# Order of the Vector engine's work inside the per-group edge pipeline step

A Trainium2 kernel in raw Bass, reviewed for correctness before it was run.

## The reference

~~~python
import numpy as np
import jax
import jax.numpy as jnp
def _softmax(x, axis=-1):
    return jax.nn.softmax(x, axis=axis)
def _gelu(x):
    return jax.nn.gelu(x, approximate=True)
def _silu(x):
    return jax.nn.silu(x)
def _sigmoid(x):
    return jax.nn.sigmoid(x)
def _layernorm(x, axis=-1, eps=1e-05):
    m = jnp.mean(x, axis=axis, keepdims=True)
    v = jnp.var(x, axis=axis, keepdims=True)
    return (x - m) / jnp.sqrt(v + eps)
def _scatter_add(tgt, idx, src, axis=0):
    return tgt.at[idx].add(src)
def _segment_sum(src, seg, n):
    return jax.ops.segment_sum(src, seg, n)
kernel_name = 'mk_gnn_resnorm_d1_gnn_r8_ed59f7'
def setup_inputs(seed: int=0):
    np.random.seed(seed)
    _w = jnp.asarray
    def _rec_inputs():
        import jax
        import jax.numpy as jnp
        _gk = jax.random.key(seed)
        x = -0.0006008 + 1.001 * jax.random.normal(jax.random.fold_in(_gk, 1), (6250, 128), jnp.float32)
        src = jax.random.randint(jax.random.fold_in(_gk, 2), (200000,), 0, 6250, jnp.int32)
        dst = jnp.minimum((6250 * jax.random.uniform(jax.random.fold_in(_gk, 3), (200000,)) ** 2.0).astype(jnp.int32), 49999)
        _o = jnp.argsort(dst, stable=True)
        src = src[_o]
        dst = dst[_o]
        edge_attr_20 = jax.random.uniform(jax.random.fold_in(_gk, 12), (200000, 20), jnp.float32, 0.0, 1)
        edge_weight = jax.random.uniform(jax.random.fold_in(_gk, 13), (200000,), jnp.float32, 0.0, 0.999998)
        return (x, src, dst, edge_attr_20, edge_weight)
    x, src, dst, edge_attr_20, edge_weight = _rec_inputs()
    def _L0_gnn_setup():
        import jax, jax.numpy as jnp
        import numpy as np
        N_ATOMS = 2500
        N_EDGES = 80000
        N_BASIS = 128
        N_RBF = 20
        N_FILT = 128
        def ssp(v):
            return jax.nn.softplus(v) - jnp.log(2.0).astype(v.dtype)
        key = jax.random.key(seed)
        ks = jax.random.split(key, 16)
        s = lambda fan_in: 1.0 / np.sqrt(fan_in)
        return {'x': jax.random.normal(ks[0], (N_ATOMS, N_BASIS), dtype=jnp.float32), 'f_ij': jax.random.uniform(ks[1], (N_EDGES, N_RBF), dtype=jnp.float32), 'rcut_ij': jax.random.uniform(ks[2], (N_EDGES,), dtype=jnp.float32), 'idx_i': jax.random.randint(ks[3], (N_EDGES,), 0, N_ATOMS), 'idx_j': jax.random.randint(ks[4], (N_EDGES,), 0, N_ATOMS), 'W_in2f': jax.random.normal(ks[5], (N_BASIS, N_FILT), dtype=jnp.float32) * s(N_BASIS), 'W_filt1': jax.random.normal(ks[6], (N_RBF, N_FILT), dtype=jnp.float32) * s(N_RBF), 'b_filt1': jnp.zeros((N_FILT,), dtype=jnp.float32), 'W_filt2': jax.random.normal(ks[7], (N_FILT, N_FILT), dtype=jnp.float32) * s(N_FILT), 'b_filt2': jnp.zeros((N_FILT,), dtype=jnp.float32), 'W_out1': jax.random.normal(ks[8], (N_FILT, N_BASIS), dtype=jnp.float32) * s(N_FILT), 'b_out1': jnp.zeros((N_BASIS,), dtype=jnp.float32), 'W_out2': jax.random.normal(ks[9], (N_BASIS, N_BASIS), dtype=jnp.float32) * s(N_BASIS), 'b_out2': jnp.zeros((N_BASIS,), dtype=jnp.float32)}
    _L0_gnn_all = _L0_gnn_setup()
    _L0_gnn_in = {k: v for k, v in _L0_gnn_all.items() if k in ('W_in2f', 'W_filt1', 'b_filt1', 'W_filt2', 'b_filt2', 'W_out1', 'b_out1', 'W_out2', 'b_out2')}
    del _L0_gnn_all
    return {'x': x, 'src': src, 'dst': dst, 'edge_attr_20': edge_attr_20, 'edge_weight': edge_weight, 'L0_gnn_W_in2f': _L0_gnn_in['W_in2f'], 'L0_gnn_W_filt1': _L0_gnn_in['W_filt1'], 'L0_gnn_b_filt1': _L0_gnn_in['b_filt1'], 'L0_gnn_W_filt2': _L0_gnn_in['W_filt2'], 'L0_gnn_b_filt2': _L0_gnn_in['b_filt2'], 'L0_gnn_W_out1': _L0_gnn_in['W_out1'], 'L0_gnn_b_out1': _L0_gnn_in['b_out1'], 'L0_gnn_W_out2': _L0_gnn_in['W_out2'], 'L0_gnn_b_out2': _L0_gnn_in['b_out2']}
def reference(x, src, dst, edge_attr_20, edge_weight, L0_gnn_W_in2f, L0_gnn_W_filt1, L0_gnn_b_filt1, L0_gnn_W_filt2, L0_gnn_b_filt2, L0_gnn_W_out1, L0_gnn_b_out1, L0_gnn_W_out2, L0_gnn_b_out2):
    import jax
    import jax.numpy as jnp
    def _L0_gnn_ref(x, f_ij, rcut_ij, idx_i, idx_j, W_in2f, W_filt1, b_filt1, W_filt2, b_filt2, W_out1, b_out1, W_out2, b_out2):
        import jax, jax.numpy as jnp
        import numpy as np
        N_ATOMS = 2500
        N_EDGES = 80000
        N_BASIS = 128
        N_RBF = 20
        N_FILT = 128
        def ssp(v):
            return jax.nn.softplus(v) - jnp.log(2.0).astype(v.dtype)
        n_atoms = x.shape[0]
        h = x @ W_in2f
        Wij = ssp(f_ij @ W_filt1 + b_filt1) @ W_filt2 + b_filt2
        Wij = Wij * rcut_ij[:, None]
        x_ij = h[idx_j] * Wij
        agg = jax.ops.segment_sum(x_ij, idx_i, num_segments=n_atoms)
        out = ssp(agg @ W_out1 + b_out1) @ W_out2 + b_out2
        return out
    x = _layernorm(x + _L0_gnn_ref(x, edge_attr_20, edge_weight, src, dst, L0_gnn_W_in2f, L0_gnn_W_filt1, L0_gnn_b_filt1, L0_gnn_W_filt2, L0_gnn_b_filt2, L0_gnn_W_out1, L0_gnn_b_out1, L0_gnn_W_out2, L0_gnn_b_out2), axis=-1)
    return x
_drawn_inputs = setup_inputs
def setup_inputs(seed=0):
    import zlib
    import numpy as np
    out = dict(_drawn_inputs(seed))
    spreads = {'L0_gnn_b_filt1': (0.0, 0.1),
     'L0_gnn_b_filt2': (0.0, 0.1),
     'L0_gnn_b_out1': (0.0, 0.1),
     'L0_gnn_b_out2': (0.0, 0.1)}
    factors = {}
    for name, (base, spread) in spreads.items():
        noise = np.random.default_rng([zlib.crc32(name.encode()), seed]).standard_normal(out[name].shape)
        drawn = base * np.exp(spread * noise) if base else spread * noise
        out[name] = jnp.asarray(drawn.astype(out[name].dtype))
    for name, factor in factors.items():
        out[name] = (out[name] * factor).astype(out[name].dtype)
    return out
~~~

## The kernel before

This version passed the check below.

Parts that the change does not touch are left out, as marked.

~~~python
import math
from contextlib import ExitStack
import concourse.bass as bass
import numpy as np
from concourse import mybir
from concourse.alu_op_type import AluOpType as ALU
P = 128
NODES, DIM, RBF = 6250, 128, 20
EDGES = 200000
TILES = 4
GROUP = TILES * P
GROUPS = -(-EDGES // GROUP)
GROUPS += GROUPS % 2
EDGES_PAD = GROUPS * GROUP
CHUNK = 4 * P
FULL_CHUNKS = NODES // CHUNK
NODE_ROWS = -(-NODES // P) * P
TABLE_ROWS = NODE_ROWS + P
WINDOW_ROWS = TABLE_ROWS
LAST_H = WINDOW_ROWS - FULL_CHUNKS * CHUNK
LAST_OUT = NODE_ROWS - FULL_CHUNKS * CHUNK
PAD_SRC = NODES
GROUP_PARTS = 98
PER_PART = GROUPS // GROUP_PARTS
COLS = 13
LN2 = math.log(2.0)
EXP_MAX = 2.0 ** 60
EPS = 1e-5
BIAS_ROWS = 96
FILL = 3
PAIRS = (GROUPS - 2 - FILL) // 2
# ... lines 32 to 34 left out
ACT = mybir.ActivationFunctionType
AX_X = mybir.AxisListType.X
# ... lines 37 to 44 left out
def plus(g, n):
    return g[0], g[1] + n
def exists(g):
    return not isinstance(g[0], int) or 0 <= g[1] < GROUPS
def build(nc, t):
    with ExitStack() as ctx:
        def sb(name, shape, dt):
            return ctx.enter_context(nc.sbuf_tensor(name, shape, dt))
        def sem(name):
            return ctx.enter_context(nc.semaphore(name))
        def dram(name, shape, dt):
            return nc.dram_tensor(name, shape, dt, kind="Internal").ap()
# ... lines 57 to 128 left out
        pre_psum = ctx.enter_context(nc.psum_tensor("pre_psum", [P, 2, GROUP], F32))
        filter_psum = ctx.enter_context(nc.psum_tensor("filter_psum", [P, 2, GROUP], F32))
        gather_psum = ctx.enter_context(nc.psum_tensor("gather_psum", [P, 2, GROUP], F32))
        total_psum = ctx.enter_context(nc.psum_tensor("total_psum", [P, 2, GROUP], F32))
# ... lines 133 to 188 left out
        def _(sp):
# ... lines 190 to 244 left out
            def step_narrow(i):
                g = plus(i, 2)
                b = g[1] % 2
                if exists(g):
                    previous(sp, pick_done, g, after)
                    load_features(g)
# ... lines 251 to 254 left out
                    sp.dma_start(window[:, b, :, :], h_parts[bass.ds(start, P), :].rearrange("n (k d) -> n k d", k=3)
                                 ).then_inc(window_loaded[b], 16)
                if exists(plus(i, 1)):
                    load_src(plus(i, 1))
            def step_general(i):
                g = plus(i, 2)
                b = g[1] % 2
                if exists(g):
                    load_features(g)
                    if not isinstance(g[0], int) or g[1] >= 2:
                        sp.wait_ge(rows_gathered[b], 64 * g[0] + 64 * (g[1] // 2))
                    sp.dma_start(dst_i[:, b, :], t["dst_cols"][:, bass.ds(number(g) * TILES, TILES)]
                                 ).then_inc(dst_b_loaded[b], 16)
                if exists(plus(i, 1)):
                    load_src(plus(i, 1))
            with sp.If(is_narrow):
# ... lines 271 to 295 left out
        def _(pool):
# ... lines 297 to 336 left out
            def step_narrow(i):
                if exists(plus(i, -1)):
                    scatter(plus(i, -1))
            def step_general(i):
                if exists(plus(i, 1)):
                    gather(plus(i, 1))
                if exists(plus(i, -1)):
                    scatter(plus(i, -1))
            pool.wait_ge(tables_zeroed, 16 * TILES)
# ... lines 346 to 359 left out
        def _(act):
# ... lines 361 to 372 left out
            act.preload_act_table_set("natural_log_exp_and_others")
            def split_h(c, tiles):
                b = c[1] % 2
                act.wait_ge(h_mm, after(c))
                previous(act, h_stored[b], c, landed)
                act.activation(h_out[:, b, 0:tiles, 0, :],
                               pre_psum[:, b, 0:tiles * DIM].rearrange("p (t d) -> p t d", d=DIM), ACT.Copy
                               ).then_inc(h_hi, 1)
                act.wait_ge(h_left, after(c))
                act.activation(h_out[:, b, 0:tiles, 1, :], h_rest[:, b, 0:tiles, :], ACT.Copy).then_inc(h_mid, 1)
            run_chunks(act, split_h, LAST_H)
            act.wait_ge(consts_loaded, 16 * 9)
            act.wait_ge(consts_made, 7)
            act.wait_ge(flag_made, 1)
            is_narrow = act.value_load(narrow[0:1, 0:1], min_val=0, max_val=1)
            act.wait_ge(cols_made, 4)
            def exponential(g):
                b = g[1] % 2
                act.wait_ge(pre_done, after(g))
                previous(act, hidden_done, g, after)
                act.activation(soft[:, b, :], pre_psum[:, b, :], ACT.Exp, bias=b_f1[:, 0:1]).then_inc(exp_done, 1)
            def columns(g):
                b = g[1] % 2
                previous(act, message_done, g, after)
                act.activation(cols[:, b, :], edge_cols[:, bass.ds(number(g), 1), :].rearrange("p a c -> p (a c)"),
                               ACT.Copy).then_inc(cols_done, 1)
            def logarithm(g):
                b = g[1] % 2
                act.wait_ge(clamp_done, after(g))
                act.activation(soft[:, b, :], soft[:, b, :], ACT.Ln, bias=1.0).then_inc(ln_done, 1)
            def copy_total(g):
                b = g[1] % 2
                act.wait_ge(total_mm_done, after(g))
                for k in range(TILES):
                    previous(act, table_added[k], g, scattered)
                act.activation(total[:, b, :], total_psum[:, b, :], ACT.Copy).then_inc(total_done, 1)
            def copy_h_dst(g):
                b = g[1] % 2
                act.wait_ge(gather_done, after(g))
                previous(act, message_done, g, after)
                act.activation(h_dst[:, b, :], gather_psum[:, b, :], ACT.Copy).then_inc(h_dst_done, 1)
            def step(i, narrow_form):
                if exists(plus(i, 1)):
                    columns(plus(i, 1))
                    exponential(plus(i, 1))
                    logarithm(plus(i, 1))
                if exists(plus(i, -1)):
                    copy_total(plus(i, -1))
                if narrow_form and exists(plus(i, 1)):
                    copy_h_dst(plus(i, 1))
            with act.If(is_narrow):
                run_groups(act, lambda i: step(i, True))
            with act.Else():
                run_groups(act, lambda i: step(i, False))
            def chunk(c, tiles):
                b, n = c[1] % 2, tiles * P
                act.wait_ge(e_agg_t, after(c))
                previous(act, e_pre, c, after)
                act.activation(agg_t[:, b, 0:n], filter_psum[:, b, 0:n], ACT.Copy).then_inc(e_agg_sb, 1)
                act.wait_ge(e_pre, after(c))
                previous(act, e_hidden, c, after)
                act.activation(soft[:, b, 0:n], pre_psum[:, b, 0:n], ACT.Exp, bias=b_o1[:, 0:1]).then_inc(e_exp, 1)
                act.wait_ge(e_clamp, after(c))
                act.activation(soft[:, b, 0:n], soft[:, b, 0:n], ACT.Ln, bias=1.0).then_inc(e_ln, 1)
                act.wait_ge(e_row, after(c))
                act.activation(rows[:, bass.ds(number(c) * CHUNK, n)], y_rows[:, b, 0:n], ACT.Copy).then_inc(e_kept, 1)
            run_chunks(act, chunk, LAST_OUT)
            act.wait_ge(e_moments, FULL_CHUNKS + 1)
            act.activation(deviation[:, :], mean_var[:, :, 1], ACT.Sqrt, bias=eps_col[:, 0:1]).then_inc(e_dev, 1)
        @block.vector
        def _(dve):
            dve.wait_ge(dst_loaded, 16)
            dve.tensor_reduce(dst_low[:, :], dst_g[:, :, :], AX_X, ALU.min).then_inc(spans_made, 1)
            dve.tensor_reduce(dst_high[:, :], dst_g[:, :, :], AX_X, ALU.max).then_inc(dve_step, 1)
            dve.wait_ge(spans_made, 1)
            dve.wait_ge(dve_step, 1)
            dve.tensor_tensor(dst_spread[:, :], dst_high[:, :], dst_low[:, :], ALU.subtract).then_inc(spans_made, 1)
            dve.tensor_copy(dst_g16[:, :], dst_g[:, :, :].rearrange("p g e -> p (g e)")).then_inc(dst16_made, 1)
            dve.wait_ge(src_loaded, 16)
            dve.tensor_copy(src_g16[:, :], src_g[:, :, :].rearrange("p g e -> p (g e)")).then_inc(src16_made, 1)
            dve.memset(rows[:, :], 0.0).then_inc(zeros_made, 1)
            def per_tile(a, b):
                return edge_cols[:, :, a:b]
            def grouped(x):
                return x.rearrange("p (g k) -> p g k", k=TILES)
            dve.wait_ge(cols_loaded, 32)
            dve.wait_ge(consts_made, 7)
            dve.tensor_copy(per_tile(0, 4), grouped(src_i[:, :])).then_inc(cols_made, 1)
            dve.tensor_copy(per_tile(4, 8), grouped(weight_c[:, :])).then_inc(cols_made, 1)
            dve.tensor_scalar(per_tile(8, 12), grouped(src_i[:, :]), -1.0, spare_row[:, 0:1], ALU.mult, ALU.add
                              ).then_inc(cols_made, 1)
            dve.wait_ge(consts_loaded, 16 * 9)
            dve.wait_ge(bias_mm, 1)
            dve.tensor_tensor(bias_tmp[:, 0, 0, :], total_psum[:, 0, 0:DIM], b_f2[:, :], ALU.add).then_inc(dve_step, 1)
            dve.tensor_tensor(bias_tmp[:, 1, 0, :], total_psum[:, 0, DIM:2 * DIM], b_o2[:, :], ALU.add
                              ).then_inc(dve_step, 1)
            steps = 3
            for part in range(3):
                dve.wait_ge(dve_step, steps)
                dve.tensor_copy(bias_hi[:, :, part, :], bias_tmp[:, :, part, :]).then_inc(dve_step, 1)
                steps += 1
                if part < 2:
                    dve.wait_ge(dve_step, steps)
                    dve.tensor_tensor(bias_tmp[:, :, part + 1, :], bias_tmp[:, :, part, :], bias_hi[:, :, part, :],
                                      ALU.subtract).then_inc(dve_step, 1)
                    steps += 1
            dve.memset(bias_f[:, :, :], 0.0).then_inc(dve_step, 1)
            dve.memset(bias_o[:, :, :], 0.0).then_inc(dve_step, 1)
            dve.wait_ge(dve_step, steps + 2)
            for which, dest in enumerate((bias_f, bias_o)):
                for part in range(3):
                    q = 32 * part
                    dve.tensor_copy(dest[q:q + 1, :, :], bias_hi[q:q + 1, which:which + 1, part, :]
                                    .to_broadcast([1, TILES, DIM])).then_inc(bias_made, 1)
            def split_h(c, tiles):
                b = c[1] % 2
                dve.wait_ge(h_hi, after(c))
                previous(dve, h_mid, c, after)
                dve.tensor_tensor(h_rest[:, b, 0:tiles, :],
                                  pre_psum[:, b, 0:tiles * DIM].rearrange("p (t d) -> p t d", d=DIM),
                                  h_out[:, b, 0:tiles, 0, :], ALU.subtract).then_inc(h_left, 1)
                dve.wait_ge(h_mid, after(c))
                dve.wait_ge(h_left, after(c))
                dve.tensor_tensor(h_out[:, b, 0:tiles, 2, :], h_rest[:, b, 0:tiles, :], h_out[:, b, 0:tiles, 1, :],
                                  ALU.subtract).then_inc(h_lo, 1)
            dve.wait_ge(spans_loaded, 32)
            dve.tensor_scalar(edge_cols[:, :, 12], base_all[:, :], row_id[:, 0:1], None, ALU.add).then_inc(cols_made, 1)
            dve.tensor_copy(base_i[:, :], base_all[0:1, :]).then_inc(dve_step, 1)
            dve.tensor_reduce(widest[:, :], spread_row[:, :], AX_X, ALU.max).then_inc(dve_step, 1)
            dve.wait_ge(dve_step, steps + 4)
            dve.tensor_scalar(narrow[:, :], widest[:, :], float(P) - 0.5, None, ALU.is_lt).then_inc(flag_made, 1)
            run_chunks(dve, split_h, LAST_H)
            dve.wait_ge(flag_made, 1)
            is_narrow = dve.value_load(narrow[0:1, 0:1], min_val=0, max_val=1)
            dve.wait_ge(cols_made, 4)
            def compare_src(g):
                b = g[1] % 2
                dve.wait_ge(cols_done, after(g))
                dve.wait_ge(src_b_loaded[b], landed(g))
                previous(dve, total_mm_done, g, after)
                for k in range(TILES):
                    tile = slice(k * P, (k + 1) * P)
                    last = dve.scalar_tensor_tensor(same[:, b, tile], src_b[:, b, tile], cols[:, b, k:k + 1],
                                                    earlier[:, :], ALU.is_equal, ALU.mult,
                                                    accum_out=n_same[:, b, k:k + 1])
                last.then_inc(same_done, 1)
            def compare_dst(g):
                b = g[1] % 2
                dve.wait_ge(cols_done, after(g))
                dve.wait_ge(dst_b_loaded[b], landed(g))
                previous(dve, gather_done, g, after)
                dve.tensor_scalar(pick[:, b, :], dst_b[:, b, :], cols[:, b, 12:13], None, ALU.is_equal
                                  ).then_inc(pick_done, 1)
            def move_repeated(g):
                b = g[1] % 2
                dve.wait_ge(same_done, after(g))
                dve.scalar_tensor_tensor(moved[:, b, :], n_same[:, b, :], 1.5, cols[:, b, 8:12],
                                         ALU.is_gt, ALU.mult).then_inc(moved_done, 1)
            def make_index(g):
                b = g[1] % 2
                dve.wait_ge(moved_done, after(g))
                for k in range(TILES):
                    previous(dve, table_added[k], g, scattered)
                dve.tensor_tensor(index[:, b, :], moved[:, b, :], cols[:, b, 0:4], ALU.add).then_inc(index_done, 1)
            def clamp(g):
                b = g[1] % 2
                dve.wait_ge(exp_done, after(g))
                dve.tensor_scalar(soft[:, b, :], soft[:, b, :], EXP_MAX, None, ALU.min).then_inc(clamp_done, 1)
            def finish_hidden(g):
                b = g[1] % 2
                dve.wait_ge(ln_done, after(g))
                previous(dve, filter_done, g, after)
                dve.scalar_tensor_tensor(hidden[:, b, :], pre_psum[:, b, :], b_f1[:, 0:1], soft[:, b, :],
                                         ALU.add, ALU.max).then_inc(hidden_done, 1)
            def sum_parts(g):
                b = g[1] % 2
                dve.wait_ge(rows_gathered[b], 64 * g[0] + 64 * (g[1] // 2 + 1))
                h3 = h_dst[:, b, :].rearrange("p (k d) -> p k d", d=DIM)
                dve.tensor_tensor(h3, h_rows[:, b, :, 0, :], h_rows[:, b, :, 1, :], ALU.add).then_inc(h_sum_step, 1)
                dve.wait_ge(h_sum_step, after(g))
                dve.tensor_tensor(h3, h3, h_rows[:, b, :, 2, :], ALU.add).then_inc(h_dst_done, 1)
            def multiply(g):
                b = g[1] % 2
                dve.wait_ge(filter_done, after(g))
                dve.wait_ge(h_dst_done, after(g))
                previous(dve, total_mm_done, g, after)
                for k in range(TILES):
                    d = slice(k * DIM, (k + 1) * DIM)
                    last = dve.scalar_tensor_tensor(message[:, b, d], filter_psum[:, b, d], cols[:, b, 4 + k:5 + k],
                                                    h_dst[:, b, d], ALU.mult, ALU.mult)
                last.then_inc(message_done, 1)
            def step(i, narrow_form):
                if exists(i):
                    compare_src(i)
                if exists(plus(i, 1)) and narrow_form:
                    compare_dst(plus(i, 1))
                if exists(i):
                    move_repeated(i)
                if exists(plus(i, 1)):
                    clamp(plus(i, 1))
                if exists(i):
                    make_index(i)
                    if not narrow_form:
                        sum_parts(i)
                    multiply(i)
                if exists(plus(i, 1)):
                    finish_hidden(plus(i, 1))
            with dve.If(is_narrow):
                run_groups(dve, lambda i: step(i, True))
            with dve.Else():
                run_groups(dve, lambda i: step(i, False))
            def chunk(c, tiles):
                b, n, first = c[1] % 2, tiles * P, number(c) * 4
                dve.wait_ge(parts_loaded[b], 80 * c[0] + 80 * (c[1] // 2 + 1))
                previous(dve, e_agg_t, c, after)
                dve.tensor_tensor(half_sum[:, b, 1, 0:n], parts[:, b, 2, 0:n], parts[:, b, 3, 0:n], ALU.add
                                  ).then_inc(e_half_b, 1)
                dve.wait_ge(e_exp, after(c))
                dve.tensor_scalar(soft[:, b, 0:n], soft[:, b, 0:n], EXP_MAX, None, ALU.min).then_inc(e_clamp, 1)
                dve.wait_ge(e_ln, after(c))
                previous(dve, e_out, c, after)
                dve.scalar_tensor_tensor(hidden[:, b, 0:n], pre_psum[:, b, 0:n], b_o1[:, 0:1], soft[:, b, 0:n],
                                         ALU.add, ALU.max).then_inc(e_hidden, 1)
                dve.wait_ge(e_out, after(c))
                previous(dve, e_kept, c, after)
                dve.tensor_tensor(y_rows[:, b, 0:n], total_psum[:, b, 0:n], x_rows[:, b, 0:n], ALU.add
                                  ).then_inc(e_row, 1)
                dve.wait_ge(e_row, after(c))
                for k in range(tiles):
                    last = dve.bn_stats(stats[:, b, k, :], y_rows[:, b, k * DIM:(k + 1) * DIM])
                last.then_inc(e_stats, 1)
                dve.wait_ge(flag_made, 1)
                dve.wait_ge(e_stats, after(c))
                for k in range(tiles):
                    last = dve.bn_aggr(chunk_mean_var[:, b, k, :], stats[:, b, k, :])
                last.then_inc(e_aggr, 1)
                dve.wait_ge(e_aggr, after(c))
                dve.tensor_copy(mean_var[:, bass.ds(first, tiles), :], chunk_mean_var[:, b, 0:tiles, :]
                                ).then_inc(e_moments, 1)
            run_chunks(dve, chunk, LAST_OUT)
            dve.wait_ge(e_kept, FULL_CHUNKS + 1)
            dve.wait_ge(e_dev, 1)
            dve.reciprocal(inv_dev[:, :], deviation[:, :]).then_inc(e_inv, 1)
            dve.wait_ge(e_inv, 1)
            dve.wait_ge(e_moments, FULL_CHUNKS + 1)
            for k in range(NODE_ROWS // P):
                d = slice(k * DIM, (k + 1) * DIM)
                dve.tensor_scalar(rows[:, d], rows[:, d], mean_var[:, k, 0:1], inv_dev[:, k:k + 1],
                                  ALU.subtract, ALU.mult).then_inc(e_norm, 1)
        @block.tensor
        def _(pe):
            pe.wait_ge(consts_loaded, 16 * 9)
            pe.wait_ge(consts_made, 7)
            pe.matmul(total_psum[:, 0, 0:DIM], minus_ln2[:, :], w_f2[:, :], start=True, stop=True)
            pe.matmul(total_psum[:, 0, DIM:2 * DIM], minus_ln2[:, :], w_o2[:, :], start=True, stop=True
                      ).then_inc(bias_mm, 1)
            def node_features(c, tiles):
                b = c[1] % 2
                pe.wait_ge(x_t_loaded[b], landed(c))
                previous(pe, h_left, c, after)
                x3 = x_t[:, b, 0:tiles * P].rearrange("d (p k) -> d k p", k=tiles)
                for k in range(tiles):
                    last = pe.matmul(pre_psum[:, b, k * DIM:(k + 1) * DIM], x3[:, k, :], w_in[:, :],
                                     start=True, stop=True)
                last.then_inc(h_mm, 1)
            run_chunks(pe, node_features, LAST_H)
            pe.wait_ge(bias_made, 6)
            pe.wait_ge(h_left, FULL_CHUNKS + 1)
            pe.wait_ge(flag_made, 1)
            is_narrow = pe.value_load(narrow[0:1, 0:1], min_val=0, max_val=1)
            def first_layer(g):
                b = g[1] % 2
                pe.wait_ge(f_loaded[b], landed(g))
                previous(pe, hidden_done, g, after)
                pe.matmul(pre_psum[:, b, :], w_f1[:, :], f_t[:, b, :], start=True, stop=True).then_inc(pre_done, 1)
            def second_layer(g):
                b = g[1] % 2
                pe.wait_ge(hidden_done, after(g))
                previous(pe, message_done, g, after)
                pe.matmul(filter_psum[:, b, :], ones_bias[:, :], bias_f[:, :, :].rearrange("q k d -> q (k d)"),
                          start=True, stop=False)
                for k in range(TILES):
                    d = slice(k * DIM, (k + 1) * DIM)
                    last = pe.matmul(filter_psum[:, b, d], hidden[:, b, k * P:(k + 1) * P], w_f2[:, :],
                                     start=False, stop=(k == TILES - 1))
                last.then_inc(filter_done, 1)
            def sum_repeated(g):
                b = g[1] % 2
                pe.wait_ge(message_done, after(g))
                pe.wait_ge(same_done, after(g))
                previous(pe, total_done, g, after)
                for k in range(TILES):
                    d = slice(k * DIM, (k + 1) * DIM)
                    last = pe.matmul(total_psum[:, b, d], same[:, b, k * P:(k + 1) * P], message[:, b, d],
                                     start=True, stop=True)
                last.then_inc(total_mm_done, 1)
            def gather(g):
                b = g[1] % 2
                pe.wait_ge(pick_done, after(g))
                pe.wait_ge(window_loaded[b], landed(g))
                previous(pe, h_dst_done, g, after)
                for k in range(TILES):
                    for part in range(3):
                        last = pe.matmul(gather_psum[:, b, k * DIM:(k + 1) * DIM], pick[:, b, k * P:(k + 1) * P],
                                         window[:, b, part, :], start=(part == 0), stop=(part == 2))
                last.then_inc(gather_done, 1)
            def step(i, narrow_form):
                if exists(plus(i, 1)):
                    first_layer(plus(i, 1))
                if exists(i):
                    second_layer(i)
                if exists(plus(i, -1)):
                    sum_repeated(plus(i, -1))
                if narrow_form and exists(plus(i, 1)):
                    gather(plus(i, 1))
            with pe.If(is_narrow):
                run_groups(pe, lambda i: step(i, True))
            with pe.Else():
                run_groups(pe, lambda i: step(i, False))
            pe.wait_ge(total_done, GROUPS)
            pe.wait_ge(message_done, GROUPS)
            def chunk(c, tiles):
                b, n = c[1] % 2, tiles * P
                pe.wait_ge(e_half_a, after(c))
                pe.wait_ge(e_half_b, after(c))
                previous(pe, e_agg_sb, c, after)
                for k in range(tiles):
                    d = slice(k * DIM, (k + 1) * DIM)
                    for s in range(2):
                        last = pe.matmul(filter_psum[:, b, d], half_sum[:, b, s, d], ident[:, :],
                                         start=(s == 0), stop=(s == 1))
                last.then_inc(e_agg_t, 1)
                pe.wait_ge(e_agg_sb, after(c))
                previous(pe, e_hidden, c, after)
                pe.matmul(pre_psum[:, b, 0:n], w_o1[:, :], agg_t[:, b, 0:n], start=True, stop=True).then_inc(e_pre, 1)
                pe.wait_ge(e_hidden, after(c))
                previous(pe, e_row, c, after)
                pe.matmul(total_psum[:, b, 0:n], ones_bias[:, :],
                          bias_o[:, 0:tiles, :].rearrange("q k d -> q (k d)"), start=True, stop=False)
                for k in range(tiles):
                    d = slice(k * DIM, (k + 1) * DIM)
                    last = pe.matmul(total_psum[:, b, d], hidden[:, b, k * P:(k + 1) * P], w_o2[:, :],
                                     start=False, stop=(k == tiles - 1))
                last.then_inc(e_out, 1)
            run_chunks(pe, chunk, LAST_OUT)
def kernel(x, src, dst, edge_attr_20, edge_weight, L0_gnn_W_in2f, L0_gnn_W_filt1, L0_gnn_b_filt1, L0_gnn_W_filt2,
           L0_gnn_b_filt2, L0_gnn_W_out1, L0_gnn_b_out1, L0_gnn_W_out2, L0_gnn_b_out2):
    import concourse.bacc as bacc
    from concourse.bass_utils import run_bass_kernel_spmd
    extra = EDGES_PAD - EDGES
    src_p = np.concatenate([np.asarray(src), np.full(extra, PAD_SRC, np.int32)])
    dst_p = np.pad(np.asarray(dst), (0, extra), mode="edge")
    def columns(a):
        return np.ascontiguousarray(a.reshape(GROUPS * TILES, P).T)
    def filled(a, n):
        return np.pad(np.asarray(a), ((0, n - a.shape[0]), (0, 0)))
    arrays = {
        "x": filled(x, NODE_ROWS),
        "x_t": np.ascontiguousarray(filled(x, WINDOW_ROWS).T),
        "f_t": np.ascontiguousarray(filled(edge_attr_20, EDGES_PAD).T),
        "src": src_p,
        "dst": dst_p,
        "src_cols": columns(src_p),
        "dst_cols": columns(dst_p),
        "weight_cols": columns(np.pad(np.asarray(edge_weight), (0, extra))),
        "w_in": L0_gnn_W_in2f, "w_f1": L0_gnn_W_filt1, "b_f1": L0_gnn_b_filt1,
        "w_f2": L0_gnn_W_filt2, "b_f2": L0_gnn_b_filt2, "w_o1": L0_gnn_W_out1,
        "b_o1": L0_gnn_b_out1, "w_o2": L0_gnn_W_out2, "b_o2": L0_gnn_b_out2,
    }
    arrays = {f"in_{n}": np.ascontiguousarray(a) for n, a in arrays.items()}
    nc = bacc.Bacc("TRN2", target_bir_lowering=False, num_devices=1)
    t = {n[3:]: nc.dram_tensor(n, a.shape, mybir.dt.from_np(a.dtype), kind="ExternalInput").ap()
         for n, a in arrays.items()}
    t["out"] = nc.dram_tensor("out", (NODES, DIM), F32, kind="ExternalOutput").ap()
    build(nc, t)
    return run_bass_kernel_spmd(nc, [arrays], core_ids=[0]).results[0]["out"]
~~~

## The change

The change reorders the Vector engine's step so that the next group's hidden layer is finished directly after its clamp, ahead of the current group's message multiply. The Tensor engine can then start `second_layer` of the next group sooner. Computing the scatter index, which only the later scatter needs, moves to the end of the step, so its wait for earlier scatters no longer holds back the message product.

~~~diff
--- before.py
+++ after.py
@@ -569,15 +569,15 @@
                 if exists(i):
                     move_repeated(i)
                 if exists(plus(i, 1)):
                     clamp(plus(i, 1))
+                if exists(plus(i, 1)):
+                    finish_hidden(plus(i, 1))
                 if exists(i):
-                    make_index(i)
                     if not narrow_form:
                         sum_parts(i)
                     multiply(i)
-                if exists(plus(i, 1)):
-                    finish_hidden(plus(i, 1))
+                    make_index(i)
             with dve.If(is_narrow):
                 run_groups(dve, lambda i: step(i, True))
             with dve.Else():
                 run_groups(dve, lambda i: step(i, False))
~~~

## The check

The check is the build for the chip, then a run in the instruction-level simulator with its race detector on. The run must end, and the outputs must be finite and agree with the reference within bounds. The ways it can end:

A. it passes
B. a data race: two accesses to the same memory (SBUF, PSUM or DRAM) that nothing orders, a PSUM bank conflict among them
C. a semaphore race: a wait that different increments can meet, or an increment or clear that is not ordered with a wait and can change what the wait sees
D. deadlock or hang: instructions wait on each other for ever, whether the build finds the cycle, the simulator stops, or the run times out
E. NaN or inf turns up in an output or on the way
F. wrong values: finite, but they differ from the reference by more than the check allows
G. a read of memory that was never written or still holds another tile's data, or an access out of bounds
H. the build refuses the kernel: no space, an operand or instruction that the hardware rules do not allow, or a check of the builder such as low-precision accumulation
I. the chip stops the program with an error

## The review, before the run

The arithmetic is untouched. Only the order of `finish_hidden(i+1)`, `multiply(i)` (in the general form with `sum_parts(i)` just before it) and `make_index(i)` on the Vector queue changes. The question is which waits elsewhere relied on the old order. Buffers alternate by `g[1] % 2`, so `previous(...)` is read as a wait on group g-2. The general path's explicit `64 * (g[1] // 2)` wait agrees with that.

**Deadlock.**
- `finish_hidden(i+1)` waits for `ln_done(i+1)`. `logarithm(i+1)` needs only `clamp_done(i+1)`, issued just before it on the Vector queue.
- Its other wait, `filter_done(i-1)`, comes from `second_layer(i-1)`, which needs `hidden_done(i-1)` and `message_done(i-3)`. Both are from earlier steps.
- `multiply(i)` needs `filter_done(i)`, `h_dst_done(i)` and `total_mm_done(i-2)`. None of these depends on `index_done(i)`.
- `make_index(i)` waits for the scatter of i-2, whose index and total are produced by earlier work. No cycle appears.

**Hidden, soft, pre_psum.** `exponential(g)` and `first_layer(g)` wait for `hidden_done` of g-2. `finish_hidden` still signals after its reads of `pre_psum` and `soft`. Safe.

**filter_psum, message, h_dst.** `second_layer` and `copy_h_dst` wait for `message_done` of g-2 explicitly. `multiply` waits for `total_mm_done` of g-2. None leaned on `hidden_done` following `multiply`. Safe.

**same, n_same, moved, index.** `same` is guarded by `total_mm_done`. `n_same` and `moved` stay on the Vector queue with `same_done` and `moved_done` waits. `index` is guarded by `table_added[k]`. Safe.

**cols: the least trusted place.** ScalarE writes it in `columns(g)`, whose only release is `previous(act, message_done, g, after)`. Writing group i+2 into `cols[:, b, :]` therefore waits only for `message_done(i)`.

The Vector readers are `compare_src` (0:4), `compare_dst` (12), `move_repeated` (8:12), `multiply` (4:8) and `make_index` (0:4). In the old order `multiply` came last, so `last.then_inc(message_done, 1)` signalled that every reader was finished.

In the new order `make_index(i)` runs after that increment and still reads `cols[:, b, 0:4]`. Concretely, for group 0:
- Vector step 0 ends with `multiply(0)`, which makes `message_done` 1, then `make_index(0)` reads `cols[:, 0, 0:4]`.
- ScalarE step 1 opens with `columns(2)`. It waits for `message_done >= 1` and overwrites all 13 columns of `cols[:, 0, :]`.

Another ordering path would have to reach ScalarE before `columns(i+2)`. In step i ScalarE waits on `message_done(i-1)`, `pre_done(i+1)`, `hidden_done(i-1)`, `clamp_done(i+1)`, `total_mm_done(i-1)`, `table_added` for i-3 and, in the narrow form, `gather_done(i+1)` with `message_done(i-1)`. The `table_added` wait covers only the index of i-3, and none implies `index_done(i)`. The pair is an unordered read and write on two engines. The Trainium skill's architecture overview says the engines are independent and synchronise only through semaphores.

The window is real. ScalarE can already be waiting on `message_done(i)` and go at once. From group 2 on, `make_index` may also sit in its `table_added` wait while `columns` overwrites the source ids. The index would then use group i+2's rows and the scatter would go to wrong table rows. The race detector should report the `cols` conflict before the output comparison. Both forms contain it.

**Counts, shapes, numerics.** Every increment still happens once per group, and the shapes, dtypes and operands are the same. The tail waits on `total_done` and `message_done` keep their values. The build has nothing new to refuse.

Releasing `cols` on `index_done` instead would restore the order, since `make_index` is now the last reader.

Chances: A 4%, B 88%, C 1%, D 3%, E 0.5%, F 2.5%, G 0.5%, H 0.3%, I 0.2%.

Forecast: B

## The result

The version failed with a data race.

~~~text
RaceCondition: Single-core race (core 0)
WRITE(cols) without proper synchronization with prior op READ(cols) which is DVE instruction #70, but this WRITE is only synchronized with DVE instructions through #69.
Prior Instruction I-1628 : DVE TensorTensor wait:S[moved_done]>=1 out=[dt.int32@index_set:[[8, 128], [1, 4]]] in=[dt.float32@moved_set:[[8, 128], [1, 4]], dt.float32@cols_set:[[26, 128], [1, 4]]] op=AluOpType.add  update:S[index_done]++1
Current Instruction I-1155 : ACT Activation wait:S[message_done]>=1 out=[dt.float32@cols_set:[[26, 128], [1, 13]]] in=[dt.float32@edge_cols_set+26:[[5096, 128], [1, 13]], 0, 1, 0] func=ActivationFunctionType.Copy  update:S[cols_done]++1
~~~

## The repair

A later version passed the same check. Against the failing version:

~~~diff
--- before.py
+++ after.py
@@ -387,19 +387,19 @@
             is_narrow = act.value_load(narrow[0:1, 0:1], min_val=0, max_val=1)
             act.wait_ge(cols_made, 4)
             def exponential(g):
                 b = g[1] % 2
                 act.wait_ge(pre_done, after(g))
                 previous(act, hidden_done, g, after)
                 act.activation(soft[:, b, :], pre_psum[:, b, :], ACT.Exp, bias=b_f1[:, 0:1]).then_inc(exp_done, 1)
             def columns(g):
                 b = g[1] % 2
-                previous(act, message_done, g, after)
+                previous(act, index_done, g, after)
                 act.activation(cols[:, b, :], edge_cols[:, bass.ds(number(g), 1), :].rearrange("p a c -> p (a c)"),
                                ACT.Copy).then_inc(cols_done, 1)
             def logarithm(g):
                 b = g[1] % 2
                 act.wait_ge(clamp_done, after(g))
                 act.activation(soft[:, b, :], soft[:, b, :], ACT.Ln, bias=1.0).then_inc(ln_done, 1)
             def copy_total(g):
                 b = g[1] % 2
                 act.wait_ge(total_mm_done, after(g))
~~~

## Why

**The fault.** `cols` has two slots, chosen by `b = g[1] % 2`. ScalarE fills a slot in `columns(g)`. Before the change, its only release for reuse was `previous(act, message_done, g, after)`. VectorE reads the slot in `compare_src`, `compare_dst`, `move_repeated`, `make_index` and `multiply`.

`message_done` is raised by the last instruction of `multiply`. In the old step `make_index(i)` stood before `multiply(i)`, so that increment came after every read of the slot. The change put `make_index(i)` after `multiply(i)` and left the release on `message_done`. The read `cols[:, b, 0:4]` in `make_index` then fell after the signal that gives the slot back.

**How the message comes about.** The prior instruction is a DVE TensorTensor add that reads four columns at the start of `cols` and raises `index_done`. Only `make_index` does this. Its `wait:S[moved_done]>=1` fits group 0, because `moved_done` rises once per group.

The current instruction is an ACT Copy that writes 13 columns at the start of `cols`, which is slot 0. It reads `edge_cols_set+26`. With 13 columns per group, 26 is group 2, the next user of slot 0. Its wait is `message_done>=1`, which `multiply(0)` meets.

VectorE emits the four products of `multiply(0)`, then the single add of `make_index(0)`. Instruction #69 is therefore the product that raises `message_done`, and #70 is the add. The write is ordered behind #69 and not behind #70, which is what the tool says. The place in code order gives #69 its identity; the message does not print that instruction.

**The repair.** One line changes: `previous(act, message_done, g, after)` in `columns` becomes `previous(act, index_done, g, after)`. `make_index(g)` is now the last VectorE reader of the slot, and its increment comes from the instruction that does the read. The other readers of group g stand earlier in the same VectorE queue, so `index_done` covers them as well.

This cures the fault, since the overwrite now waits for the read itself. By the code shown, the new wait closes no cycle: `make_index(g)` waits for `moved_done` of its own group and for the scatters of group g-2, and it queues behind `finish_hidden(g+1)` and `multiply(g)`. The ScalarE work that these need, up to `logarithm(g+1)`, stands before `columns(g+2)` in ScalarE's order. The version with this line passed the check.

**What has nothing to do with it.** Moving `finish_hidden` ahead of `multiply` plays no part, because it reads `pre_psum`, `b_f1` and `soft` and never `cols`. The `message_done` waits in `copy_h_dst` and `second_layer` are still right, because `multiply` is the reader they guard against.

**What is not settled.** The run stopped at this conflict, so no output of the failing version is shown. The message does not say whether it arose in the narrow or the general form; both hold the same pair. The cost of the later release, which now also waits on the scatters through `make_index`, is not measured.

## On a chip

It could do harm: the Trainium skill's architecture overview says engines run in parallel, synchronise only through semaphores, and that unsynchronised access to the same memory is a real hazard. From group 2 on the code lets `make_index` stand waiting on `table_added` while `message_done` has already released ScalarE, so the index could be built from a later group's source ids and the scatter could hit wrong rows. No run on a chip is shown.

## The review in hindsight

The review was right, in letter and in cause. The deciding step was to list all VectorE readers of `cols` and compare them with its only release: "In the new order `make_index(i)` runs after that increment and still reads `cols[:, b, 0:4]`."

It then worked the case with numbers, `multiply(0)`, `make_index(0)` and `columns(2)` with `message_done >= 1`. `make_index(0)` and `columns(2)` are the two instructions in the tool's message, and `message_done>=1` is the wait printed with the write.

It also listed ScalarE's other waits in the step and found that none implied `index_done(i)`. That closed the remaining way in which the pair might have been ordered. The fix it named, releasing `cols` on `index_done`, is the line the repair changed.

Its remark that both forms contain the fault follows from the shared `step` code, but the run shows only one report.

## What to carry to other kernels

When instructions on one engine are reordered, list for every buffer the semaphore that lets another engine overwrite it, and check that the increment still covers the last read, for example by coming from the last reader or from a compute instruction behind it in that engine's queue. A release tied to one reader says nothing of a read that stands behind it in the queue. Unless some other wait already orders the overwrite behind it, a read moved behind the increment needs the release moved to an increment that covers the read, such as its own completion, as the passing version did with `index_done`.
